# A change to a kernel

A Trainium2 kernel in raw Bass. Each change is traced through the code before it is run; then its result is given, and at the end why.

## The inputs

From the reference program:

~~~python
kernel_name = 'mk_adaln_d1_jaxref_r4_b2df3d'
~~~

The reference program's inputs, by name, type and shape:

~~~text
L0_attn_x: float32 [2, 2048, 256]
L0_attn_Wq: float32 [256, 256]
L0_attn_bq: float32 [256]
L0_attn_Aq: float32 [8, 256]
L0_attn_Bq: float32 [256, 8]
L0_attn_Wk: float32 [256, 256]
L0_attn_bk: float32 [256]
L0_attn_Ak: float32 [8, 256]
L0_attn_Bk: float32 [256, 8]
L0_attn_Wv: float32 [256, 256]
L0_attn_bv: float32 [256]
L0_attn_Av: float32 [8, 256]
L0_attn_Bv: float32 [256, 8]
L0_attn_Wo: float32 [256, 256]
L0_attn_bo: float32 [256]
L0_attn_Ao: float32 [8, 256]
L0_attn_Bo: float32 [256, 8]
L0_ffn_gate_w: float32 [8, 256]
L0_ffn_shared_gate: float32 [512, 256]
L0_ffn_shared_up: float32 [512, 256]
L0_ffn_shared_down: float32 [256, 512]
L0_ffn_r_gate: float32 [8, 512, 256]
L0_ffn_r_up: float32 [8, 512, 256]
L0_ffn_r_down: float32 [8, 256, 512]
L0_c: float32 [2, 256]
L0_wmod: float32 [256, 1536]
~~~

## The kernel

This version passes the check below. Parts that the changes do not touch are left out, as marked.

~~~python
from contextlib import ExitStack
import numpy as np
import concourse.bass as bass
from concourse import mybir
F32 = mybir.dt.float32
BF16 = mybir.dt.bfloat16
U32 = mybir.dt.uint32
ALU = mybir.AluOpType
ACT = mybir.ActivationFunctionType
AX = mybir.AxisListType
P = 128
B, S, D = 2, 2048, 256
H, DH = 16, 16
R = 8
LORA_SCALE = 2.0
F, E = 512, 8
T = B * S
HALF = D // P
FC = F // P
CH = 512
NCH = T // CH
CPB = S // CH
TPC = CH // P
NT = T // P
KT = S // P
NH = B * H
NTILE = NT + E - 1
NSLOT = NTILE * P
ZERO = 3
EPS = 1e-5
AHEAD = 2
HROWS = 4 * DH
LROWS = 2 * DH
HT = KT // 2
HS = S // 2
PAIRS = HT * CPB
LEAD = 12
UNITS = 2 * PAIRS
STACK = 16 * 8
LOWS = 16 * 6
MROWS = LOWS + 16 * 4
UQ = 2 * D // P
EARLY = 2 * CPB
SLOTS = 6
BESIDE = 8
TAGS = 4
XW = D + TAGS
RING = 3
TURN_AT = 2
NSC = 4
NX = 4
NB = 3
# ... lines 53 to 58 stand in the diff
class Region:
    def __init__(self, nc, start, end):
        self.nc, self.at, self.end = nc, start, end
    def __call__(self, name, shape, dt=F32):
        size = int(np.prod(shape[1:])) * (2 if dt == BF16 else 4)
        t = self.nc.alloc_sbuf_tensor_at(name, shape, dt, offset=self.at)
        self.at += -(-size // 32) * 32
        assert self.at <= self.end, name
        return t
class Steps:
    def __init__(self, eng, sem):
        self.eng, self.sem, self.count, self.loop = eng, sem, 0, None
    def __call__(self, ins):
        ins.then_inc(self.sem, 1)
        self.count += 1
        self.eng.wait_ge(self.sem, self.count if self.loop is None else self.loop + self.count)
    def turns(self, index, per):
        self.loop, self.first = index * per, self.count
    def close(self, trips, per):
        assert self.count == self.first + per, (self.count, self.first, per)
        self.count, self.loop = self.first + trips * per, None
class Ring:
    def __init__(self):
        self.place, self.released = {}, []
        count = {"dve": 0, "act": 0}
        for n in range(NH + 1):
            for m in range(PAIRS if n < NH else 0):
                for u in range(2):
                    self.add((n, m, u), "dve", count)
                if n and m == TURN_AT:
                    self.add((n - 1, "turned"), "act", count)
        self.add((NH - 1, "turned"), "act", count)
        self.total = count
    def add(self, what, engine, count):
        self.place[what] = len(self.released)
        count[engine] += 1
        self.released.append((engine, count[engine]))
    def bank(self, what):
        return 4 + self.place[what] % RING
    def made(self, what):
        return self.place[what] + 1
    def taken(self, what):
        return self.released[self.place[what]][1]
def buffers(name, shape, dt, region, n=2):
    return [region(f"{name}{i}", shape, dt) for i in range(n)]
def block_kernel(nc, io, out):
    with ExitStack() as ctx:
        def sem(name):
            return ctx.enter_context(nc.semaphore(name))
        ps = ctx.enter_context(nc.psum_tensor("ps", [P, 8, 512], F32))
# ... lines 109 to 111 left out
        o_dram = scratch("head_out", (NH, P, CH))
        rl_dram = scratch("inverse_sums", (NH * CPB, CH))
        n2_dram = scratch("n2_rows", (NCH, P, TPC, D))
        mod_dram = scratch("ffn_modulation", (B, 2, D))
        x1_dram = scratch("x1_rows", (NCH, P, TPC, D))
        xg_dram = scratch("biased_rows", (CPB, P, TPC, D))
        x2_dram = scratch("x2_rows", (T + P, D))
        xs_dram = scratch("sorted_in", (NSLOT, XW))
# ... lines 120 to 135 left out
        zero_row = held("zero_row", [P, XW])
        sums = held("sums", [P, CH])
        tags = held("tags", [P, NT + 1, TAGS])
        iotas = held("iotas", [P, E + NT + NTILE])
        stage_at = held.at
# ... lines 141 to 149 left out
        head_out = r("head_out_sb", [P, CH])
        prob_at = r.at
# ... lines 152 to 169 left out
        gtmp_at = r.at
        x_t = [v_all[:, KT + TPC * g:KT + TPC * (g + 1), :] for g in range(CPB)]
        x_t += [t[:] for t in buffers("x_t", [P, TPC, D], F32, r, CPB)]
        hT = buffers("hT", [P, HALF, CH], F32, r)
        qf = buffers("qf", [P, CH], F32, r, UQ)
        parts = buffers("parts", [P, 3, CH], BF16, r, SLOTS)
        stats = buffers("stats", [P, TPC, 6], F32, r)
        mv = r("mv", [P, NCH, TPC, 2])
        std = r("std", [P, NCH, TPC])
        r = Region(nc, r.at, queries_at)
# ... lines 180 to 183 left out
        rest = buffers("rest", [P, CH], F32, r, UQ)
        adapters_at = r.at
# ... lines 186 to 188 left out
        hT += [r(f"hT{n}", [P, HALF, CH]) for n in range(2, CPB)]
# ... lines 190 to 195 left out
        before = r("before", [P, P])
# ... lines 197 to 200 left out
        l_in = buffers("l_in", [P, HALF, CH], F32, r, CPB)
        o_in = buffers("o_in", [P, HALF, CH], F32, r, CPB)
        xg = buffers("xg", [P, TPC, D], F32, Region(nc, down_at, queries_at), CPB)
        o_first = buffers("o_first", [P, HALF, CH], F32, Region(nc, stage_at, stage_at + 4 * KT * D), CPB)
        r = Region(nc, stage_at, late_at)
        h2T = r("h2T", [P, HALF, T])
        after_h2T = r.at
        xg += [r(f"xg{g}", [P, TPC, D]) for g in range(CPB, NCH)]
        n2 = buffers("n2", [P, TPC, D], F32, r, NN2)
        after_n2 = r.at
        sgate = buffers("sgate", [P, CH], F32, r)
        hid = [r("hid0", [P, FC, CH])]
# ... lines 213 to 225 left out
        stats2 = buffers("stats2", [P, TPC, 6], F32, r)
        mv2 = r("mv2", [P, NCH, TPC, 2])
        std2 = r("std2", [P, NCH, TPC])
        shift2 = r("shift2", [P, NCH, TPC])
        xs = [r("xs0", [P, XW])]
        eout = buffers("eout", [P, D], F32, Region(nc, after_n2, after_n2 + 2 * 4 * CH), NX)
        r = Region(nc, after_h2T, after_n2)
        xr = buffers("xr", [P, TPC, D], F32, r)
        hid.append(r("hid1", [P, FC, CH]))
        ymod = r("ymod", [P, TPC, D])
        sc_x = buffers("sc_x", [P, XW], F32, r, NSC)
        xs += [r(f"xs{n}", [P, XW]) for n in range(1, NX)]
# ... lines 238 to 301 left out
        s_rl = sem("s_rl")
# ... lines 303 to 322 left out
        s_n2T = sem("s_n2T")
        s_h2T = sem("s_h2T")
# ... lines 325 to 329 left out
        s_route = sem("s_route")
        s_sig = sem("s_sig")
        s_scaled = sem("s_scaled")
        s_shifted = sem("s_shifted")
        s_scx = [sem(f"s_scx{u}") for u in range(NSC)]
        s_scat = [sem(f"s_scat{u}") for u in range(NSC)]
        s_xr = [sem(f"s_xr{u}") for u in range(2)]
# ... lines 337 to 341 left out
        s_x2st = [sem(f"s_x2st{u}") for u in range(2)]
# ... lines 343 to 366 left out
        rows = lambda dram, t, n: dram[bass.ds(t * P, n * P), :].rearrange("(t p) d -> p t d", p=P)
# ... lines 368 to 370 left out
        def moments(dve, step, g):
            dve.wait_ge(s_x[g], 16)
            for t in range(TPC):
# ... lines 374 to 376 left out
            for t in range(TPC):
                a = dve.bn_aggr(mv[:, g, t, :], stats[g % 2][:, t, :])
            a.then_inc(s_var, 1)
        def normalize(dve, step, g):
            dve.wait_ge(s_std, g + 1)
            step(dve.reciprocal(std[:, g, :], std[:, g, :]))
            for t in range(TPC):
# ... lines 384 to 386 left out
        def load_rows(eng, g):
            eng.dma_start(x_t[g], rows(io["x"], g * TPC, TPC)).then_inc(s_x[g], 16)
# ... lines 389 to 416 left out
        def adapt(pe, first):
            for m in range(first, first + 2):
# ... lines 419 to 422 left out
        def turn_chunk(pe, g):
            pe.wait_ge(s_norm, g + 1)
            wait(pe, s_hT, g)
            for k in range(HALF):
                for t in range(TPC):
# ... lines 428 to 442 left out
        def setup_vector(dve, step):
            def effective(first):
                dve.wait_ge(s_lora, first // 2 + 1)
                for m in range(first, first + 2):
# ... lines 447 to 487 left out
        def project_sync(sp):
            def store(g, *which):
                for o in which:
                    n, half = unit(g, o), o % 2
                    sp.wait_ge(s_qf_free, UQ + n + 1)
                    dst = qk_dram[o // 2].rearrange("s (b c) t -> c s b t", b=B)
                    b, j = g // CPB, g % CPB
                    sp.dma_start(dst[half * P:(half + 1) * P, :, b:b + 1, j * CH:(j + 1) * CH].squeeze(2),
                                 parts[n % SLOTS][:]).then_inc(s_parts[n % SLOTS], 16)
            for g in range(CPB):
                store(g, 0, 2)
            parts_stored(sp, EARLY)
            stack_high(sp, (0, 0), 0)
            store(0, 1)
            store(0, 3)
            stack_low(sp, (0, 0), 0)
            store(1, 1)
            stack_low(sp, (0, 0), 1)
            store(1, 3)
            stack_high(sp, (0, 1), 0)
            store(2, 1)
            stack_high(sp, (0, 1), 1)
            store(2, 3)
            stack_low(sp, (0, 1), 0)
            store(3, 1)
            stack_low(sp, (0, 1), 1)
            store(3, 3)
            for dst, src in late_loads:
                sp.dma_start(dst[:], src).then_inc(s_late, 16)
            for g in range(CPB, NCH - 1):
                store(g, *range(UQ))
            store(NCH - 1, 0, 1)
            maxima(sp, (0, 0))
            store(NCH - 1, 2, 3)
        def project_tensor(pe):
# ... lines 523 to 532 left out
            def modulation(c):
                wait(pe, s_mod, c - 1)
# ... lines 535 to 596 left out
        def project_scalar(act):
# ... lines 598 to 601 left out
            def modulate(g):
                act.wait_ge(s_xn_free, g + 1)
                wait(act, s_v, 1 + 2 * (g - CPB + 1))
# ... lines 605 to 609 left out
            def take(g, o):
                n = unit(g, o)
                slot, bank, scale = n % UQ, 2 + n % 2, 0.25 if o < 2 else 1.0
                act.wait_ge(s_unit, n + 1)
                act.wait_ge(s_qf_free, n + 1)
                act.activation(qf[slot][:], ps[:, bank, :], ACT.Identity, bias=bqk[:, o:o + 1], scale=scale)
                act.wait_ge(s_parts[n % SLOTS], 16 * (n // SLOTS + 1))
                act.activation(parts[n % SLOTS][:, 0, :], ps[:, bank, :], ACT.Identity, bias=bqk[:, o:o + 1],
                               scale=scale).then_inc(s_qbank_free, 1)
# ... lines 619 to 626 left out
            for g in range(CPB):
# ... lines 628 to 631 left out
                take(g, 0)
# ... lines 633 to 636 left out
                take(g, 2)
# ... lines 638 to 640 left out
            for g in range(CPB):
                if g == CPB - 1:
                    modulate(CPB)
                take(g, 1)
                if g:
                    middle(unit(g - 1, 3))
                take(g, 3)
# ... lines 648 to 651 left out
            for g in range(CPB, NCH - 1):
                modulate(g + 1)
                for o in range(UQ):
                    take(g, o)
                    middle(unit(g, o) - 1)
            for o in range(UQ):
                take(NCH - 1, o)
# ... lines 659 to 664 left out
        def project_vector(dve, step):
            dve.sem_inc(s_vbank_free, 1)
            def v(g, half):
                dve.wait_ge(s_v, 2 * g + half + 2)
                dve.tensor_tensor(v_all[:, TPC * g + 2 * half:TPC * g + 2 * half + 2, :],
# ... lines 670 to 693 left out
        def fill_ones(pool, step, p):
            for u in range(2):
                step(pool.memset(k_low[p][u * HROWS + LROWS:u * HROWS + LROWS + 2, :], 1.0))
        def project_gpsimd(pool, step):
            pool.sem_inc(s_qf_free, UQ)
            for p in range(NB):
                pool.sem_inc(s_mrows[p], 64)
                step(pool.memset(vs[p][:], 0.0))
                step(pool.memset(vs[p][:, :, DH:DH + 1], 1.0))
            fill_ones(pool, step, 0)
            pool.sem_inc(s_rows, 1)
            def remainder(n):
                pool.wait_ge(s_qbank_free, AHEAD + n + 1)
                pool.tensor_tensor(rest[n % UQ][:], qf[n % UQ][:], parts[n % SLOTS][:, 0, :],
                                   ALU.subtract).then_inc(s_rest, 1)
            def last_part(n):
                pool.wait_ge(s_mid, n + 1)
                pool.tensor_tensor(parts[n % SLOTS][:, 2, :], rest[n % UQ][:], parts[n % SLOTS][:, 1, :],
                                   ALU.subtract).then_inc(s_qf_free, 1)
            remainder(0)
            for n in range(1, EARLY):
                remainder(n)
                last_part(n - 1)
            last_part(EARLY - 1)
            for n in range(EARLY, UQ * NCH):
                remainder(n)
                if n > EARLY:
                    last_part(n - 1)
                if n == UQ * CPB + 3:
                    pool.wait_ge(s_vbank_free, 1 + 2 * CPB)
                    pool.wait_ge(s_qf_free, UQ + n)
                    fill_ones(pool, step, 1)
                    stage(pool, (0, 0))
                if n == UQ * NCH - 3:
                    split_maxima(pool, step, 0)
            last_part(UQ * NCH - 1)
        num = lambda h: NB * h[0] + h[1]
        nth = lambda h: h[0] + h[1] // NB
        buf = lambda h: h[1] % NB
        plus = lambda h, k: (h[0], h[1] + k)
        SUM_HEADS = ((0, H), (H, H + H // 2), (H + H // 2, NH))
        def sum_halves(part):
            first, last = (CPB * h for h in SUM_HEADS[part])
            n, w, at, col = last - first, CH // 2, (0, 0, P // 2)[part], (0, CH // 2, CH // 2)[part]
            return [(sums[at + h * n:at + (h + 1) * n, col:col + w], slice(first, last), slice(h * w, (h + 1) * w))
                    for h in range(2)]
        def fetch_sums(sp, part):
            sp.wait_ge(s_hstore, 16 * (SUM_HEADS[part][1] + 1))
            for dst, pairs, cols in sum_halves(part):
# ... lines 743 to 756 stand in the diff
            mine = slice(num(h) * DH, (num(h) + 1) * DH)
            for part in range(2):
                at = slice(u * HROWS + part * LROWS, u * HROWS + (part + 1) * LROWS)
                eng.dma_start(q_high[p][at, :], q_parts[0:2, mine, u * HS:(u + 1) * HS]).then_inc(done, 16)
                eng.dma_start(k_high[p][at, :], k_parts[part:part + 1].to_broadcast([2, B * D, S])[:, mine, :]
                              ).then_inc(done, 16)
        def stack_low(eng, h, u):
            p, q_parts, k_parts = buf(h), qk_dram[0], qk_dram[1]
            mine, first = slice(num(h) * DH, (num(h) + 1) * DH), u * HROWS
            eng.dma_start(q_low[p][first:first + LROWS, :], q_parts[0:3:2, mine, u * HS:(u + 1) * HS]
                          ).then_inc(s_mrows[p], 16)
            for n, part in enumerate((2, 0)):
                at = slice(first + n * DH, first + (n + 1) * DH)
                eng.dma_start(k_low[p][at, :], k_parts[part, mine, :]).then_inc(s_mrows[p], 16)
        def stack(eng, h):
            for u in range(2):
                stack_high(eng, h, u)
            for u in range(2):
                stack_low(eng, h, u)
        def maxima(sp, h):
            p = buf(h)
            sp.wait_ge(s_mb, num(h) + 1)
            for u in range(2):
                for m in range(2):
                    row = u * HROWS + LROWS + m
                    sp.dma_start(q_low[p][row:row + 1, :].rearrange("a (t c) -> a t c", t=HT),
                                 mb[p][u * HT:(u + 1) * HT, m, :]).then_inc(s_mrows[p], 16)
        def attend_sync(sp):
            parts_stored(sp, UQ * NCH)
            def head_store(h):
                sp.wait_ge(s_head, num(h) + 1)
                sp.dma_start(o_dram[bass.ds(num(h), 1)].squeeze(0), head_out[:]).then_inc(s_hstore, 16)
            def turn(h, last):
                if last >= 2:
                    sp.wait_ge(s_score, 2 * KT * num(h))
                    stack(sp, plus(h, 2))
                head_store(plus(h, -1))
                if last >= 1:
                    maxima(sp, plus(h, 1))
                prepare(num(h))
            def prepare(n):
                if n == X_AT - 1:
                    sp.wait_ge(s_gates, 1)
                    sp.dma_start(mod_dram.unsqueeze(0), rowmod[0:1, :, 1:3, :]).then_inc(s_modst, 16)
                if n == X_AT:
                    sp.wait_ge(s_modst, 16)
                    for b in range(B):
                        for v, k in ((0, 0), (0, 1), (1, 0), (1, 1)):
                            sp.dma_start(colffn[:, b, v, k:k + 1], mod_dram[b, v, k * P:(k + 1) * P].unsqueeze(1)
                                         ).then_inc(s_colffn, 16)
                    for c in range(CPB):
                        sp.dma_start(xg[c][:], rows(io["x"], (CPB + c) * TPC, TPC)).then_inc(s_xin, 16)
# ... lines 809 to 812 left out
                if n == XB_AT + 1:
                    sp.wait_ge(s_xgst, 16 * CPB)
                    for c in range(CPB):
                        sp.dma_start(xg[c][:], rows(io["x"], c * TPC, TPC)).then_inc(s_xin, 16)
                if n == FIRST_AT:
                    fetch_sums(sp, 0)
                if n == FIRST_AT + 1:
# ... lines 820 to 823 left out
                if n == FIRST_AT + 2:
                    store_inverse(sp, 0)
                if n == FIRST_AT + 3:
# ... lines 827 to 830 left out
                if n == NEXT_AT:
                    fetch_sums(sp, 1)
                if n == NEXT_AT + 2:
# ... lines 834 to 836 left out
                if n == NEXT_AT + 3:
# ... lines 838 to 852 left out
        def wait_for_places(pe, *items):
            before = [ring.released[ring.place[what] - RING] for what in items if ring.place[what] >= RING]
            for engine, semaphore in (("dve", s_ring), ("act", s_turned)):
                wait(pe, semaphore, max([n for e, n in before if e == engine], default=0))
        def max_pair(pe, h, m):
# ... lines 858 to 863 left out
            for u in range(2):
                mine = slice(u * HROWS, (u + 1) * HROWS)
                pe.matmul(ps[:, ring.bank((n, m, u)), :], q_high[p][mine, t * P:(t + 1) * P],
                          k_high[p][mine, c * CH:(c + 1) * CH], start=True, stop=True).then_inc(s_max, 1)
# ... lines 868 to 872 left out
        def attend_tensor(pe):
# ... lines 874 to 876 left out
            def scores(h, kt, i):
# ... lines 878 to 881 left out
                for n, (keys, queries) in enumerate(((k_high[p], q_high[p]), (k_low[p], q_low[p]))):
                    for u in range(2):
                        mine = slice(u * HROWS, u * HROWS + (LROWS + 2 if n else HROWS))
                        mm = pe.matmul(ps[:, 2 * i + u, :], keys[mine, kt * P:(kt + 1) * P],
                                       queries[mine, i * CH:(i + 1) * CH], start=(n == 0), stop=(n == 1))
                mm.then_inc(s_score, 1)
            def weigh(h, kt):
                if kt == 0:
                    pe.wait_ge(s_vs, num(h) + 1)
                    pe.wait_ge(s_head, num(h))
                pe.wait_ge(s_exp_free, AHEAD + 2 * KT * num(h) + 2 * kt + 2)
                for j in range(CPB):
                    mm = pe.matmul(ps[32 * j:32 * j + 32, 7, :], vs[buf(h)][:, kt, :],
                                   prob[:, kt % 2, j * CH:(j + 1) * CH], start=(kt == 0), stop=(kt == KT - 1))
                mm.then_inc(s_prob_free, 1)
            def turn(h, after):
                for kt in range(1, KT + 1 if after else KT):
                    this = (h, kt) if kt < KT else (plus(h, 1), 0)
                    following = (h, kt + 1) if kt + 1 < KT else (plus(h, 1), kt + 1 - KT)
                    first, who = LEAD + 2 * (kt - 1), plus(h, 1)
                    if first >= PAIRS:
                        first, who = first - PAIRS, plus(h, 2)
                    beside = after >= (1 if who == plus(h, 1) else 2)
                    scores(*this, 1)
                    if beside:
                        max_pair(pe, who, first)
                    if first == TURN_AT and num(who) <= NH:
                        turn_maxima(pe, plus(who, -1))
                    weigh(h, kt - 1)
                    if beside:
                        max_pair(pe, who, first + 1)
                    if after or kt + 1 < KT:
                        scores(*following, 0)
                if not after:
                    weigh(h, KT - 1)
            pe.wait_ge(s_rows, 1)
            for m in range(BESIDE, LEAD):
                max_pair(pe, (0, 1), m)
            pe.wait_ge(s_mod, 4)
            scores((0, 0), 0, 0)
            scores((0, 0), 0, 1)
            scores((0, 0), 1, 0)
            for n in range(NH):
                turn((0, n), min(NH - 1 - n, 2))
        def reduce_pair(dve, h, m):
            n, t, c = num(h), m // CPB, m % CPB
            for u in range(2):
                what = (n, m, u)
                at = u * HT + t
                dve.wait_ge(s_max, ring.made(what))
                dve.tensor_reduce(mx[n % 2][:, at, c:c + 1], ps[:, ring.bank(what), :], AX.X,
                                  ALU.max).then_inc(s_ring, 1)
        def negate(dve, n):
            dve.wait_ge(s_ring, ring.taken((n, PAIRS - 1, 1)))
            dve.tensor_reduce(mneg[:], mx[n % 2][:], AX.X, ALU.max, negate=True).then_inc(s_neg, 1)
        def attend_vector(dve, step):
            for n in range(1, NH):
                for m in range(BESIDE if n == 1 else 0, PAIRS):
# ... lines 940 to 949 stand in the diff
            act.wait_ge(s_max, ring.made(what))
            wait(act, s_mb, n)
            act.copy(turned_sb[:], ps[0:KT, ring.bank(what), 0:P]).then_inc(s_turned, 1)
        def attend_scalar(act):
            act.sem_inc(s_exp_free, AHEAD)
            act.sem_inc(s_hstore, 16)
            act.activation(std[:, 0, 0:1], eps[:, 0:1], ACT.Exp)
            act.wait_ge(s_qf_free, UQ + UQ * NCH)
            def exps(n, kt):
                act.wait_ge(s_prob_free, KT * n + kt + 1)
                for half in range(2):
                    act.wait_ge(s_score, 2 * KT * n + 2 * kt + half + 1)
                    act.activation(prob[:, kt % 2, :].rearrange("p (u c n) -> p u c n", u=2, c=2)[:, :, half, :],
                                   ps[:, 2 * half:2 * half + 2, :], ACT.Exp).then_inc(s_exp_free, 1)
            def head_copy(n):
                act.wait_ge(s_prob_free, AHEAD + KT * (n + 1))
                act.wait_ge(s_hstore, 16 * (n + 1))
                act.copy(head_out[:], ps[:, 7, :]).then_inc(s_head, 1)
            for n in range(NH):
                for kt in range(KT):
                    exps(n, kt)
                    if n and kt == 0:
                        head_copy(n - 1)
                    if n + 1 < NH and LEAD + 2 * (kt - 1) == PAIRS + TURN_AT:
                        take_turned(act, n + 1)
            head_copy(NH - 1)
        def stage(pool, h):
            n = num(h)
            pool.tensor_copy(vs[buf(h)][:, :, 0:DH],
                             v_all[:, bass.ds(n // H * KT, KT), bass.ds(n % H * DH, DH)]).then_inc(s_vs, 1)
        def split_maxima(pool, step, n):
            p = n % NB
            pool.wait_ge(s_turned, n + 1)
            pool.wait_ge(s_mrows[p], 64 + MROWS * (n // NB))
            step(pool.tensor_copy(mb[p][:, 0, :], turned_sb[:]))
            pool.tensor_tensor(mb[p][:, 1, :], turned_sb[:], mb[p][:, 0, :], ALU.subtract).then_inc(s_mb, 1)
        def attend_gpsimd(pool, step):
            pool.wait_ge(s_late, 16 * len(late_loads))
            pool.tensor_copy(zero_row[:, D:XW], tags[:, NT, :]).then_inc(s_ones, 1)
            pool.wait_ge(s_ones, 1)
            pool.wait_ge(s_vbank_free, 1 + 2 * NCH)
            padded = xs_dram.rearrange("(n p) d -> p n d", p=P)
            def zero(piece):
                pool.dma_start(padded[:, bass.ds(piece * ZERO, ZERO), :],
                               zero_row[:].unsqueeze(1).to_broadcast([P, ZERO, XW])).then_inc(s_zero, 16)
            def bias(turn, b):
                pool.wait_ge(s_xin, 16 * CPB * (turn + 1))
                for c in range(CPB):
                    hold(pool)
                    pool.tensor_tensor(xg[c][:], xg[c][:], gbo[:, bass.ds(b, 1), :].to_broadcast([P, TPC, D]),
                                       ALU.add).then_inc(s_xb, 1)
            def following(n):
# ... lines 1002 to 1004 left out
                if i < E and u == 0:
                    pool.dma_start(rgT[:, bass.ds(i, 1)], io["rgT"][:, bass.ds(i, 1)]).then_inc(s_expert, 16)
# ... lines 1007 to 1014 left out
            pool.dma_start(x2_dram[T:T + P, :], zero_row[:, 0:D]).then_inc(s_zero, 16)
# ... lines 1016 to 1025 left out
            for n in range(2, NH):
# ... lines 1027 to 1032 left out
                if n == FIRST_AT + 6:
# ... lines 1034 to 1037 left out
                if n == NEXT_AT + 6:
# ... lines 1039 to 1044 left out
        def load_heads(sp, dst, c, b, k, done):
            heads = o_dram[bass.ds(b * H + k * (H // HALF), H // HALF)]
            sp.dma_start(dst[:, k, :], heads[:, bass.ds(32 * c, 32), :][:, 0:DH, :]).then_inc(done, 16)
        def load_inverse(sp, c, b, k, done):
            inv = rl_dram.rearrange("(n j) t -> n j t", j=CPB)[bass.ds(b * H + k * (H // HALF), H // HALF)]
            sp.dma_start(l_in[c][:, k, :], inv[:, bass.ds(c, 1), :].to_broadcast([H // HALF, DH, CH])
                         ).then_inc(done, 16)
        def merge_sync(sp):
            def store_x1(g):
                sp.wait_ge(s_x1, g + 1)
                sp.dma_start(x1_dram[g], xg[g][:]).then_inc(s_x1st, 16)
            def store_n2(g):
                sp.wait_ge(s_n2, g + 1)
                sp.dma_start(n2_dram[g], n2[g % NN2][:]).then_inc(s_n2st[g % NN2], 16)
# ... lines 1059 to 1094 left out
        def gate_up(pe, g, fc):
            bank = GATE_BANK[fc % 2]
            pe.wait_ge(s_gu_free, FC * g + fc + 1)
            for w, at in ((wgT, bank), (wuT, bank + 1)):
                for k in range(HALF):
                    mm = pe.matmul(ps[:, at, :], w[:, k, fc * P:(fc + 1) * P],
                                   h2T[:, k, bass.ds(g * CH, CH)], start=(k == 0), stop=(k == 1))
# ... lines 1102 to 1110 left out
        def merge_tensor(pe):
# ... lines 1112 to 1116 left out
            def out_proj(g):
                o, w = (o_first[g], woT) if g < CPB else (o_in[g - CPB], woT1)
                pe.wait_ge(s_on, min(g + 1, CPB) if g < CPB else 2 * CPB)
                wait(pe, s_onlast, g - CPB + 1)
                wait(pe, s_x1, g - 1)
                for t in range(TPC):
# ... lines 1123 to 1126 left out
            def turn(g):
                pe.wait_ge(s_n2, g + 1)
                wait(pe, s_h2T, g)
                for k in range(HALF):
                    for t in range(TPC):
                        mm = pe.transpose(ps[:, 2 + k, t * P:(t + 1) * P], n2[g % NN2][:, t, k * P:(k + 1) * P],
                                          ident[:])
                mm.then_inc(s_n2T, 1)
            def route_logits(g):
                pe.wait_ge(s_h2T, g + 1)
                pe.wait_ge(s_lg, g + 1)
                for t in range(TPC):
                    for k in range(HALF):
                        at = g * CH + t * P
                        mm = pe.matmul(ps[:, 7, t * E:(t + 1) * E], h2T[:, k, at:at + P],
# ... lines 1142 to 1167 left out
        def merge_vector(dve, step):
# ... lines 1169 to 1176 left out
            def moments2(g):
                dve.wait_ge(s_x1, g + 1)
                for t in range(TPC):
                    st = dve.bn_stats(stats2[g % 2][:, t, :], xg[g][:, t, :])
                step(st)
                hold(dve)
                for t in range(TPC):
                    a = dve.bn_aggr(mv2[:, g, t, :], stats2[g % 2][:, t, :])
                a.then_inc(s_var2, 1)
            def factors(g):
                dve.wait_ge(s_std2, g + 1)
                step(dve.reciprocal(std2[:, g, :], std2[:, g, :]))
                dve.scalar_tensor_tensor(shift2[:, g, :], mv2[:, g, :, 0], -1.0, std2[:, g, :], ALU.mult,
                                         ALU.mult).then_inc(s_shift2, 1)
            dve.wait_ge(s_xb, NCH)
            dve.wait_ge(s_xg, 16 * CPB)
            residual(0)
            moments2(0)
            factors(0)
            invert(dve, 2)
            for g in range(1, NCH):
                residual(g)
                moments2(g)
                factors(g)
                if 2 <= g < NCH - 2:
                    divide(g - 2)
        def merge_scalar(act):
            act.sem_inc(s_lg, 1)
            def root2(g):
                act.wait_ge(s_var2, g + 1)
                act.activation(std2[:, g, :], mv2[:, g, :, 1], ACT.Sqrt, bias=eps[:, 0:1]).then_inc(s_std2, 1)
            def normalize2(g):
                act.wait_ge(s_shift2, g + 1)
                wait(act, s_n2st[g % NN2], 16 * (g // NN2))
                for t in range(TPC):
                    a = act.activation(n2[g % NN2][:, t, :], xg[g][:, t, :], ACT.Identity,
                                       bias=shift2[:, g, t:t + 1], scale=std2[:, g, t:t + 1])
                a.then_inc(s_n2, 1)
            def take(g):
                act.wait_ge(s_n2T, g + 1)
                b = g // CPB
                for k in range(HALF):
                    a = act.activation(h2T[:, k, g * CH:(g + 1) * CH], ps[:, 2 + k, :], ACT.Identity,
                                       bias=colffn[:, b, 0, k:k + 1], scale=colffn[:, b, 1, k:k + 1])
                a.then_inc(s_h2T, 1)
            def take_logits(g):
                act.wait_ge(s_lgp, g + 1)
                act.copy(logits[:, TPC * g:TPC * (g + 1), :].rearrange("p t e -> p (t e)"),
                         ps[:, 7, 0:TPC * E]).then_inc(s_lg, 1)
            act.activation(std[:, 0, 0:1], eps[:, 0:1], ACT.Sqrt)
            act.wait_ge(s_colffn, 16 * 4 * B)
# ... lines 1228 to 1238 stand in the diff
            for g in range(4, NCH):
                take(g - 2)
                root2(g)
                take_logits(g - 3)
                normalize2(g)
            shared_silu(act, 0, 0)
            take(6)
            take_logits(5)
            shared_silu(act, 0, 1)
            take(7)
            take_logits(6)
            shared_silu(act, 0, 2)
            take_logits(7)
            shared_silu(act, 0, FC - 1)
        def shared_hidden(dve, g, u, fc):
            dve.wait_ge(s_silu, FC * g + fc + 1)
            if fc == 0:
                wait(dve, s_y, g - 1)
            dve.tensor_tensor(hid[u][:, fc, :], sgate[fc % 2][:], ps[:, GATE_BANK[fc % 2] + 1, :],
                              ALU.mult).then_inc(s_gu_free, 1)
        def route_vector(dve, step):
            for fc in range(FC - 1):
                shared_hidden(dve, 0, 0, fc)
            by_tile = lambda a: a.unsqueeze(2).to_broadcast([P, NT, E])
            by_expert = lambda a: a.unsqueeze(1).to_broadcast([P, NT, E])
            less8, firsts, tiles = iotas[:, 0:E], iotas[:, E:E + NT], iotas[:, E + NT:E + NT + NTILE]
            dve.wait_ge(s_lg, NCH + 1)
            step(dve.tensor_reduce(rmax[:], logits[:], AX.X, ALU.max))
            step(dve.tensor_tensor(rt[:], logits[:], by_tile(rmax[:]), ALU.is_ge))
            step(dve.tensor_tensor(rt[:], rt[:], by_expert(less8), ALU.mult))
            step(dve.tensor_reduce(rix[:], rt[:], AX.X, ALU.min))
            dve.tensor_tensor(onehot[:], by_expert(less8), by_tile(rix[:]), ALU.is_equal).then_inc(s_oh, 1)
            shared_hidden(dve, 0, 0, FC - 1)
            merged(dve)
            dve.wait_ge(s_rank, 1)
            in_tile, totals = (ps[:, RANK_BANK, k * NT * E:(k + 1) * NT * E].rearrange("p (t e) -> p t e", e=E)
                               for k in range(2))
            a, b = ra, rb
            step(dve.tensor_copy(a[:], totals))
            for s in (1, 2, 4, 8, 16):
                dve.tensor_copy(b[:, 0:s, :], a[:, 0:s, :])
                step(dve.tensor_tensor(b[:, s:, :], a[:, s:, :], a[:, :NT - s, :], ALU.add))
                a, b = b, a
            step(dve.tensor_tensor(cmp8[:], a[:, NT - 1, :].unsqueeze(2).to_broadcast([P, E, NT]),
                                   firsts.unsqueeze(1).to_broadcast([P, E, NT]), ALU.is_gt))
            need, p, q, at = (segs[:, k, :] for k in range(4))
            step(dve.tensor_reduce(need, cmp8[:], AX.X, ALU.add))
            step(dve.tensor_copy(p, need))
            for s in (1, 2, 4):
                dve.tensor_copy(q[:, 0:s], p[:, 0:s])
                step(dve.tensor_tensor(q[:, s:], p[:, s:], p[:, :E - s], ALU.add))
                p, q = q, p
            step(dve.tensor_tensor(at, p, need, ALU.subtract))
            shared_hidden(dve, 1, 1, 0)
            step(dve.tensor_scalar(at, at, float(P), None, ALU.mult))
            step(dve.tensor_tensor(rt[:], a[:], totals, ALU.subtract))
            step(dve.tensor_tensor(rt[:], rt[:], in_tile, ALU.add))
            shared_hidden(dve, 1, 1, 1)
            step(dve.tensor_tensor(rt[:], rt[:], by_expert(at), ALU.add))
            step(dve.tensor_tensor(rt[:], rt[:], onehot[:], ALU.mult))
            step(dve.tensor_reduce(rix[:], rt[:], AX.X, ALU.add))
            dve.tensor_copy(slot[:], rix[:])
            step(dve.tensor_tensor(tcmp[:], tiles.unsqueeze(2).to_broadcast([P, NTILE, E]),
                                   p.unsqueeze(1).to_broadcast([P, NTILE, E]), ALU.is_ge))
            step(dve.tensor_reduce(tile_f[:], tcmp[:], AX.X, ALU.add))
            dve.tensor_scalar(tile_e[:], tile_f[:], float(E - 1), None, ALU.min).then_inc(s_route, 1)
        def route_scalar(act):
# ... lines 1306 to 1354 stand in the diff
            for t in range(NT + 2):
                if t < NT:
                    scale(t)
                if 1 <= t <= NT:
                    shift(t - 1)
                if t >= 2:
                    scatter(t - 2)
        def shared_tensor(pe):
            def down(g, u):
                pe.wait_ge(s_gu_free, AHEAD + FC * (g + 1))
                for t in range(TPC):
                    for fc in range(FC):
                        mm = pe.matmul(ps[:, DOWN_BANK[u] + t // 2, t % 2 * D:(t % 2 + 1) * D],
                                       hid[u][:, fc, t * P:(t + 1) * P],
                                       wdT[:, fc, :], start=(fc == 0), stop=(fc == FC - 1))
                mm.then_inc(s_y, 1)
            def gate_up_all(g):
                for fc in range(FC):
                    gate_up(pe, g, fc)
            with pe.Fori(0, NCH // 2 - 1) as i:
                for u in range(2):
                    gate_up_all(2 * i + u + 1)
                    down(2 * i + u, u)
            gate_up_all(NCH - 1)
            down(NCH - 2, 0)
            down(NCH - 1, 1)
        def shared_silu(act, g, fc):
            act.wait_ge(s_gu, FC * g + fc + 1)
            act.wait_ge(s_gu_free, FC * g + fc + 1)
            act.activation(sgate[fc % 2][:], ps[:, GATE_BANK[fc % 2], :], ACT.Silu).then_inc(s_silu, 1)
        def shared_scalar(act):
            route_scalar(act)
            with act.Fori(1, NCH) as g:
                for fc in range(FC):
                    shared_silu(act, g, fc)
        def shared_vector(dve, step):
            def hidden(g, u):
                for fc in range(FC):
                    shared_hidden(dve, g, u, fc)
            def residual(g, u, nth, b):
                dve.wait_ge(s_y, g + 1)
                step(dve.tensor_tensor(ymod[:], ps[:, DOWN_BANK[u]:DOWN_BANK[u] + 2, :].rearrange(
                                           "p c (t d) -> p (c t) d", d=D),
                                       rowmod[:, bass.ds(b, 1), 3, :].to_broadcast([P, TPC, D]), ALU.mult))
                dve.wait_ge(s_xr[u], 16 * (nth + 1))
                dve.tensor_tensor(xr[u][:], xr[u][:], ymod[:], ALU.add).then_inc(s_x2, 1)
                dve.wait_ge(s_x2, g + 2)
            dve.sem_inc(s_x2, 1)
            for fc in range(2, FC):
                shared_hidden(dve, 1, 1, fc)
            with dve.Fori(0, NCH // 2 - 1) as i:
# ... lines 1406 to 1418 left out
        def turns(eng, turn, lead, step=None):
# ... lines 1420 to 1422 left out
            with eng.Fori(0, trips - 1) as i:
# ... lines 1424 to 1434 left out
        def routed_load(sp, k):
            u = tbuf(k)
            wait(sp, s_xs_free, tnum(k) - NX + 1)
            wait(sp, s_sel, tnum(k) - NX + 1)
            sp.dma_start(xs[u][:], xs_dram[bass.ds(tnum(k) * P, P), :]).then_inc(s_xs[u], 16)
        def routed_sync(sp):
            with sp.Fori(1, NTILE // NX) as i:
# ... lines 1442 to 1447 left out
        def routed_tensor(pe):
            pe.wait_ge(s_expert, 16 * E)
            pe.wait_ge(s_expert_late, 32 * E)
            def turn_in(k):
                pe.wait_ge(s_xsc, tnum(k) + 1)
                wait(pe, s_xsT, tnum(k))
# ... lines 1454 to 1463 left out
            def gate(k):
# ... lines 1465 to 1468 left out
                wait(pe, s_esig, tnum(k) - 1)
                gate_or_up(k, gate_w, egate_bank(k), s_egate)
            def up(k):
                pe.wait_ge(s_up_w, tnum(k) + 1)
                wait(pe, s_ehT, tnum(k) - 1)
                gate_or_up(k, up_w, eup_bank(k), s_eup)
            def down(k):
# ... lines 1476 to 1478 left out
                wait(pe, s_eout, tnum(k) - 1)
                for c in range(FC):
                    mm = pe.matmul(ps[:, 6 + u, 0:D], ehT[u][:, c, :], rdT[:, bass.ds(e, 1), c, :].squeeze(1),
                                   start=(c == 0), stop=(c == FC - 1))
                mm.then_inc(s_ey, 1)
            def expert_of(k):
                return pe.value_load(tile_e[0:1, bass.ds(tnum(k), 1)], min_val=0, max_val=E - 1)
# ... lines 1486 to 1495 left out
        def routed_scalar(act):
            def silu(k):
                u = pair(k)
                act.wait_ge(s_egate, tnum(k) + 1)
                wait(act, s_ehT, tnum(k) - 1)
                act.activation(esig[u][:].rearrange("p c n -> p (c n)"), ps[:, egate_bank(k), :],
                               ACT.Silu).then_inc(s_esig, 1)
            def weights(k):
                u = pair(k)
                e = act.value_load(tile_e[0:1, bass.ds(tnum(k), 1)], min_val=0, max_val=E - 1)
                wait(act, s_egate, tnum(k) - 1)
                act.copy(gate_w[u][:], rgT[:, bass.ds(e, 1)].squeeze(1)).then_inc(s_gate_w, 1)
                wait(act, s_eup, tnum(k) - 1)
                act.copy(up_w[u][:], ruT[:, bass.ds(e, 1)].squeeze(1)).then_inc(s_up_w, 1)
# ... lines 1510 to 1514 left out
            act.wait_ge(s_route, 1)
# ... lines 1516 to 1518 left out
        def routed_vector(dve, step, last_residual):
# ... lines 1520 to 1524 left out
            def rows_in(k):
                dve.wait_ge(s_xs_free, tnum(k) + 1)
                wait(dve, s_eup, tnum(k) - 1)
                dve.tensor_copy(xsT[pair(k)][:].rearrange("p c n -> p (c n)"), ps[:, 0, 0:D]).then_inc(s_xsT, 1)
            def hidden(k):
# ... lines 1530 to 1532 left out
                wait(dve, s_ey, tnum(k) - 1)
                dve.tensor_tensor(ehT[u][:].rearrange("p c n -> p (c n)"), esig[u][:].rearrange("p c n -> p (c n)"),
                                  ps[:, eup_bank(k), :], ALU.mult).then_inc(s_ehT, 1)
            def select(k):
                u, flag = pair(k), xs[tbuf(k)][:, D + 2:D + 4]
                wait(dve, s_eout, tnum(k) - 1)
# ... lines 1539 to 1541 left out
            def index(k):
                u = tbuf(k)
                wait(dve, s_ost[u], 16 * tnth(k))
                dve.tensor_copy(cix[u][:], xs[u][:, D + 1:D + 2]).then_inc(s_ix, 1)
            def take(k):
                dve.wait_ge(s_ey, tnum(k) + 1)
                dve.wait_ge(s_sel, tnum(k) + 1)
                dve.wait_ge(s_ix, tnum(k) + 1)
                dve.tensor_tensor(eout[tbuf(k)][:], ps[:, 6 + pair(k), 0:D], gsel[pair(k)][:],
                                  ALU.mult).then_inc(s_eout, 1)
# ... lines 1552 to 1556 left out
            def turn(k):
# ... lines 1558 to 1567 left out
                if this:
                    take(this)
# ... lines 1570 to 1573 left out
        def routed_gpsimd(pool):
            for u in range(2):
                pool.wait_ge(s_x2st[u], 16 * NCH // 2)
            def gather(k):
                u = tbuf(k)
                pool.wait_ge(s_ix, tnum(k) + 1)
                wait(pool, s_out, tnum(k) - NX + 1)
                hold(pool)
                pool.indirect_dma_start(x2_in[u][:], None, x2_dram, bass.IndirectOffsetOnAxis(cix[u][:, 0:1], 0)
                                        ).then_inc(s_x2in[u], 16)
            def scatter(k):
                u = tbuf(k)
                before_k = (k[0], k[1] - 1)
                wait(pool, s_ost[tbuf(before_k)], 16 * (tnth(before_k) + 1))
                pool.wait_ge(s_out, tnum(k) + 1)
                hold(pool)
                pool.indirect_dma_start(out, bass.IndirectOffsetOnAxis(cix[u][:, 0:1], 0), eout[u][:], None
# ... lines 1591 to 1639 left out
def laid_out(a):
# ... lines 1641 to 1645 left out
    at = lambda n: a["L0_attn_" + n]
    ffn = lambda n: a["L0_ffn_" + n]
    token = (np.arange(P)[:, None] + P * np.arange(NT + 1))[:, :, None]
    return {
        "x": at("x").reshape(T, D),
        "cT": a["L0_c"].T.reshape(HALF, P, B).transpose(1, 0, 2),
        "wmod": a["L0_wmod"].reshape(HALF, P, 6 * D).transpose(1, 0, 2),
        "loA": np.stack([at("A" + n) for n in names], 1),
        "loB": np.stack([at("B" + n).T for n in names], 1),
        "wT": np.stack([by_rows(at("W" + n)) for n in names], 1),
        "bqk": np.concatenate([at("bq").reshape(HALF, P), at("bk").reshape(HALF, P)]).T,
        "bv": at("bv"),
        "bo": at("bo"),
# ... lines 1659 to 1684 left out
~~~

## The check

Each version is built for the chip and then run in the instruction-level simulator with its race detector on. The run must end, and the outputs must be finite and agree with the reference within bounds. A version can fail by a data race, a semaphore race, a deadlock, NaN or inf, wrong values, a read of memory that it has not written, or a refusal by the build. The simulator fills memory that was never written with NaN and refuses most reads of bytes that still belong to an earlier tile. The race detector takes semaphore waits and drains, with what follows from them, as order. Queue order serves between TensorE's matmuls and transposes, except in the row-tile case below; on another engine it does not order a compute instruction's write after an earlier compute instruction's read, whatever the distance. It also counts as data races, when nothing orders them, two engines on one PSUM bank and 32-partition quadrant, reads included; two matmuls from different row tiles of one tiling mode into one bank and quadrant; and two Pool instructions in which different Q7 cores both read or both write the same 16 partitions, the cores being counted from each operand's start partition. A wait on an engine's compute instruction covers its earlier compute instructions. Most reads of SBUF or PSUM bytes last written under another tensor's name are refused, padding included.

## Change 1, to the kernel above

~~~diff
--- before.py
+++ after.py
@@ -53,6 +53,7 @@
 NN2 = 3
 X_AT, XB_AT = 2, 4
 FIRST_AT, NEXT_AT = 17, 24
+PIECES = 8
 def wait(eng, semaphore, n):
     if not isinstance(n, int) or n > 0:
         eng.wait_ge(semaphore, n)
@@ -743,14 +744,15 @@
                 sp.dma_start(dst, o_dram.rearrange("n (j r) t -> (n j) r t", r=32)[pairs, DH, cols]
                              ).then_inc(s_sums, 16)
         def store_inverse(sp, part):
-            sp.wait_ge(s_rl, part + 1)
+            sp.wait_ge(s_rl, PIECES * (part + 1))
             for src, pairs, cols in sum_halves(part):
                 sp.dma_start(rl_dram[pairs, cols], src).then_inc(s_rlst, 16)
-        def invert(dve, part):
+        def invert(dve, part, first=0, last=PIECES):
             at, col = ((0, P), (0, P // 2), (P // 2, P))[part], (0, CH // 2, CH // 2)[part]
-            mine = sums[at[0]:at[1], col:col + CH // 2]
+            w = CH // 2 // PIECES
+            mine = sums[at[0]:at[1], col + first * w:col + last * w]
             dve.wait_ge(s_sums, 32 * (part + 1))
-            dve.reciprocal(mine, mine).then_inc(s_rl, 1)
+            dve.reciprocal(mine, mine).then_inc(s_rl, last - first)
         def stack_high(eng, h, u, done=None):
             done = done or s_stack[buf(h)]
             p, q_parts, k_parts = buf(h), qk_dram[0], qk_dram[1]
@@ -940,10 +942,8 @@
                     reduce_pair(dve, (0, n), m)
                     if m == 0:
                         negate(dve, n - 1)
-                    if m == 0 and n == FIRST_AT + 3:
-                        invert(dve, 0)
-                    if m == 0 and n == NEXT_AT + 3:
-                        invert(dve, 1)
+                    if m % 4 == 0 and n in (FIRST_AT + 3, NEXT_AT + 3):
+                        invert(dve, int(n == NEXT_AT + 3), m // 4, m // 4 + 1)
             negate(dve, NH - 1)
         def take_turned(act, n):
             what = (n, "turned")
@@ -1228,11 +1228,11 @@
             root2(0)
             normalize2(0)
             root2(1)
+            take(0)
             normalize2(1)
-            take(0)
             root2(2)
+            take(1)
             normalize2(2)
-            take(1)
             root2(3)
             take_logits(0)
             normalize2(3)
@@ -1306,49 +1306,53 @@
             act.wait_ge(s_oh, 1)
             act.activation(tags[:, 0:NT, 0], rmax[:], ACT.Sigmoid).then_inc(s_sig, 1)
         def shared_sync(sp):
-            sp.wait_ge(s_route, 1)
-            def load(g, u):
-                sp.dma_start(xr[u][:], x1_dram[bass.ds(g, 1)].squeeze(0)).then_inc(s_xr[u], 16)
-            def token_rows(i, u):
-                wait(sp, s_scat[u], 16 * i)
-                sp.dma_start(sc_x[u][:, 0:D], n2_dram[bass.ds(i, 1), :, u, :].squeeze(0)).then_inc(s_scx[u], 16)
-            for u in range(NSC):
-                token_rows(0, u)
-            load(0, 0)
-            load(1, 1)
-            def store(g, u):
+            def load(g):
+                wait(sp, s_x2st[g % 2], 16 * (g // 2))
+                sp.dma_start(xr[g % 2][:], x1_dram[g]).then_inc(s_xr[g % 2], 16)
+            def token_rows(g):
+                for u in range(NSC):
+                    wait(sp, s_scat[u], 16 * g)
+                    sp.dma_start(sc_x[u][:, 0:D], n2_dram[g, :, u, :]).then_inc(s_scx[u], 16)
+            def store(g):
                 sp.wait_ge(s_x2, g + 2)
-                sp.dma_start(rows(x2_dram, g * TPC, TPC), xr[u][:]).then_inc(s_x2st[u], 16)
-            with sp.Fori(0, NCH // 2 - 1) as i:
-                for u in range(2):
-                    for v in range(NSC):
-                        token_rows(2 * i + u + 1, v)
-                    store(2 * i + u, u)
-                    sp.wait_ge(s_x2st[u], 16 * (i + 1))
-                    load(2 * i + u + 2, u)
-            for v in range(NSC):
-                token_rows(NCH - 1, v)
-            store(NCH - 2, 0)
+                sp.dma_start(rows(x2_dram, g * TPC, TPC), xr[g % 2][:]).then_inc(s_x2st[g % 2], 16)
+            sp.wait_ge(s_n2T, NCH)
+            token_rows(0)
+            load(0)
+            load(1)
+            token_rows(1)
+            for g in range(3):
+                token_rows(2 * g + 2)
+                store(g)
+                load(g + 2)
+                token_rows(2 * g + 3)
+            store(3)
+            load(5)
             for u in range(NSC):
                 sp.wait_ge(s_scat[u], 16 * (NT // NSC))
             for n in range(NX):
                 routed_load(sp, (0, n))
-            store(NCH - 1, 1)
+            store(4)
+            load(6)
+            store(5)
+            load(7)
+            store(6)
+            store(7)
         def scatter_gpsimd(pool, step):
-            pool.wait_ge(s_route, 1)
-            pool.wait_ge(s_sig, 1)
             pool.wait_ge(s_zero, 16 * (NTILE // ZERO + 1))
             def scale(t):
                 u, b = t % NSC, t // KT
                 pool.wait_ge(s_scx[u], 16 * (t // NSC + 1))
-                pool.tensor_copy(sc_x[u][:, D:XW], tags[:, t, :])
                 pool.tensor_tensor(sc_x[u][:, 0:D], sc_x[u][:, 0:D], rowmod[:, b, 2, :], ALU.mult).then_inc(s_scaled, 1)
             def shift(t):
                 u, b = t % NSC, t // KT
+                wait(pool, s_sig, 1 - t)
                 pool.wait_ge(s_scaled, t + 1)
+                pool.tensor_copy(sc_x[u][:, D:XW], tags[:, t, :])
                 pool.tensor_tensor(sc_x[u][:, 0:D], sc_x[u][:, 0:D], rowmod[:, b, 1, :], ALU.add).then_inc(s_shifted, 1)
             def scatter(t):
                 u = t % NSC
+                wait(pool, s_route, 1 - t)
                 pool.wait_ge(s_shifted, t + 1)
                 pool.indirect_dma_start(xs_dram, bass.IndirectOffsetOnAxis(slot[:, t:t + 1], 0), sc_x[u][:],
                                         None).then_inc(s_scat[u], 16)
~~~

### Trace

1. Hunks in order.
- `PIECES = 8` is a new constant.
- `store_inverse` waits `s_rl` for `PIECES * (part + 1)`. `invert` takes a column range of `sums` and adds `last - first` to `s_rl`.
- `attend_vector` calls `invert` at every fourth `m` of heads 20 and 27.
- `merge_scalar` moves `take(0)` before `normalize2(1)` and `take(1)` before `normalize2(2)`. These touch `h2T`, `n2`, PSUM banks 2 and 3, and `s_n2T`.
- `shared_sync` is unrolled. Its first wait changes from `s_route` to `s_n2T` at 8, and loads, token rows and stores are reordered.
- `scatter_gpsimd` moves the waits on `s_sig` and `s_route` into `shift` and `scatter`, and the `tags` copy into `shift`.

2. Pieces of `invert`. PAIRS = 8 * 4 = 32, so `m % 4 == 0` gives m = 0, 4, ..., 28 and pieces 0 to 7. w = 256 // 8 = 32 columns. Part 0 covers columns 0:32 up to 224:256 on 128 partitions. Part 1 covers 256:288 up to 480:512 on partitions 0:64. `invert(dve, 2)` uses the defaults, takes all 256 columns on partitions 64:128, and adds 8. `s_rl` therefore reaches 8, 16, 24, which are the three values `store_inverse` asks for. The eight increments come from one engine, and a wait covers the earlier ones.

3. Is an increment of 8 on a VectorE instruction legal? The printed code uses `sem_inc(s_mrows[p], 64)` and `then_inc` of 16 for DMAs. The Trainium skill's overview says compute semaphores increment by 1, without stating a refusal of larger amounts. This stays a small risk of refusal.

4. Can SP hang at `prepare(19)`, which now needs piece 7 of head 20? In `turn(19)`, SP first runs `maxima(sp, plus(h, 1))`, which waits `s_mb` at 21. That comes from `split_maxima` for head 20, which needs the turned maxima. The ring puts `(20, "turned")` after every reduction of head 20. VectorE has passed m = 28 of head 20 by then. The order closes it, and part 1 would follow the same pattern at head 27 (its `store_inverse` call is not printed).

5. Could a later fetch fill `s_sums` early for the pieces? `fetch_sums(sp, 1)` runs at head 24, after SP passed `s_rl >= 8`, so all part-0 pieces have already waited. The columns are disjoint as well.

6. ScalarE order. `take(0)` waits `s_n2T >= 1`, from `turn(0)` on TensorE, which waits `s_n2 >= 1` from `normalize2(0)`. `normalize2(0)` is still earlier. VectorE's `factors(1)` needs `root2(1)`, also still earlier. `take(1)` needs `turn(1)`, which needs `s_n2 >= 2` and `s_h2T >= 1`; both precede it now. Only `normalize2(1)` and `normalize2(2)` moved later, so a cycle would need TensorE to require `s_n2 >= 2` before `turn(0)` or `s_n2 >= 3` before `turn(1)`, and no printed line does. The call order in lines 1142 to 1167 is not visible.

7. Does the earlier `take` overwrite `o_first`? `h2T` starts at `stage_at`, as `o_first[0]` does. `take(0)` writes its first 2048 bytes for k = 0. `out_proj(0)` reads them before residual 0 and hence before `turn(0)`, whose completion is what `take(0)` waits for. `take(1)` writes the second 2048 bytes of the same buffer, also already read. `normalize2(3)` reuses n2[0] after `take(0)` saw `turn(0)` finish. No race arises here.

8. What lies under the buffers SP now fills earlier? From `after_h2T`: xr0 and xr1 take 0 to 8 KiB, over xg4 and xg5. hid1 takes 8 to 16 KiB, ymod 16 to 20 KiB, and `sc_x` 20480 to 24704 bytes, over n2[1] and n2[2]. `s_n2T >= 8` covers TensorE reads through `turn(7)`; by `s_n2 >= 8` it covers ScalarE's `normalize2(7)`, and through `s_shift2` VectorE's moments. All engine accesses of xg4, xg5 and n2 are therefore closed.

9. The DMA reads of those bytes remain: `store_x1(4)` and `store_x1(5)` from xg, and the last n2 stores, as well as the DRAM rows read back. Does something still order their completion? `s_n2T` does not imply `s_x1st` or the last `s_n2st`; the skill's DMA page says that placement on one queue is no order. SP issued these stores itself, and its lines 1059 to 1094 are left out, as is `merged`, which VectorE calls before `s_route`. If SP waited for its stores only through `s_route`, this could be a race. The printed lines do not settle that, so it stays the chief doubt. For n2_dram[0], `normalize2(3)` waits `s_n2st[0]` at 16, which the new wait inherits.

10. Pool, t = 0. `scale(0)` waits `s_scx[0]` at 16 and multiplies. At t = 1, `shift(0)` waits `s_sig` at 1 and `s_scaled` at 1, copies `tags` into columns 256:260, then adds. At t = 2, `scatter(0)` waits `s_route` at 1 and `s_shifted` at 1, which covers the copy as an earlier Pool instruction. For t >= 1, `1 - t` is at most 0 and `wait` emits nothing, but Pool already passed both values. At t = 4, `scale(4)` needs `s_scx[0]` at 32; SP's `token_rows(1)` issues that only after `s_scat[0]` at 16, so rewriting the tags is ordered behind the scatter's read. The last scatter is 31.

11. Does SP deadlock? `token_rows(1)` needs scatters 0 to 3, which need `s_route`; loads 0 and 1 are already issued. VectorE reaches `s_route` through hidden stages fed by TensorE and ScalarE. `store(0)` needs `s_x2 >= 2`, that is residual 0, using load 0. The loop covers token rows 2 to 7, stores 0 to 2 and loads 2 to 4, then `store(3)` and `load(5)`. `load(4)` waits `s_x2st[0]` at 32, met by stores 0 and 2; `load(5)` waits `s_x2st[1]` at 32, met by 1 and 3.

12. The tail. `s_scat[u]` at 128 needs scatters 28 to 31, whose token rows are issued. The four `routed_load` calls have non-positive wait counts. `load(6)` needs stores 0, 2 and 4 at 48; `load(7)` needs 1, 3 and 5. Residual 6 gets load 6 before `store(6)`. `store(7)` still follows the first routed loads, as a late residual may require. xs1 to xs3 share no bytes with xr, hid1, ymod or sc_x, so loading them before store 4 is harmless. `n2_dram[g, :, u, :]` is [128, 256], matching `sc_x[u][:, 0:D]`.

13. Weighing. No printed line gives a certain fault. The riskiest access is the early `sc_x` and `xr` fill: the engine side is closed by `sp.wait_ge(s_n2T, NCH)`, while the completion of SP's own stores rests on unprinted lines. A lost store wait could be a data race; the increment by 8 is a lesser doubt. The forecast is a pass.

Verdict before the run: it passes the check (chance of passing: 70 in 100).

### Result

The version passed the check. It also gave the right result on a Trainium2 chip.

## Why change 1 passed

A near version failed with a data race:

~~~text
RaceCondition: Single-core race (core 0)
WRITE(sc_x0_192) without proper synchronization with prior op READ(n21_157) which is PE instruction #8617, but this WRITE is only synchronized with PE instructions through #8592. The current op is SDMA packets on HWDGE queue of SP (qSPDynamicHW) engines 0,1,2,3,4,5,6,7,8,9,10,11,12,13,14,15 (#761 on engine 0).
Prior Instruction I-12865 :  PE Matmult wait:S[s_h2T]>=7 out=[dt.float32@ps_set+1024:[[4096, 128], [1, 128]]] in=[dt.float32@ident_49_set:[[128, 128], [1, 128]], dt.float32@n21_157_set:[[1024, 128], [1, 128]]] start_tensor_calc=True stop_tensor_calc=True is_transpose=True tile_size=(128, 128) tile_position=(0, 0) 
[cut]
~~~

From that version to this one:

~~~diff
--- before.py
+++ after.py
@@ -1317,4 +1317,5 @@
                 sp.wait_ge(s_x2, g + 2)
                 sp.dma_start(rows(x2_dram, g * TPC, TPC), xr[g % 2][:]).then_inc(s_x2st[g % 2], 16)
+            sp.wait_ge(s_n2T, NCH)
             token_rows(0)
             load(0)
~~~

The riskiest place is SP's early fill of `sc_x`. By the region layout, `sc_x` begins 20480 bytes past `after_h2T`, exactly where `n2[1]` begins. Chunk 7 uses `n2[7 % 3]`, the same buffer, so `token_rows(0)` may write only after `turn(7)` on TensorE has read it.

The old order came from `sp.wait_ge(s_route, 1)`. VectorE raises `s_route` after `dve.wait_ge(s_lg, NCH + 1)`, which needs `take_logits(7)`, behind `take(7)` and so behind `turn(7)`. The change drops that wait from SP and puts `sp.wait_ge(s_n2T, NCH)` in its place. The last transpose of `turn(7)` brings `s_n2T` to 8, and a wait on a compute instruction covers that engine's earlier compute instructions.

The near version lacks only this line. Its message names the pair: an SP DMA writes `sc_x0_192` while a TensorE transpose, waiting `s_h2T` at 7, reads `n21_157`. That is `turn(7)`, instruction #8617, with the write ordered only through #8592.

The rule, from the check and the message, is that a write needs a path of waits or drains from another engine's earlier reads of the same bytes. `s_n2T` at 8 also carries `s_n2` and `s_shift2` at 8, so ScalarE's and VectorE's uses are ordered too. The printed `normalize2` waits on `s_n2st` cover SP's n2 stores 0 to 4; no printed line waits for the later n2 stores or the x1 stores.

The trace in hindsight. The forecast was right. Step 8 decided it: `sc_x` lies over `n2[1]` and the start of `n2[2]`, and `s_n2T` at 8 covers `turn(7)`. The near version's message names that pair. 

Step 9 left SP's x1 stores and last n2 stores open because their waits are not printed. The simulator pass settles that the checker found them ordered; the right result on the chip shows no harm in that run but does not show which line orders them. Step 3's doubt over `then_inc(s_rl, last - first)` with 8 is settled: the build took it and the run was right. Step 6 also rested on an unprinted TensorE call order, and no deadlock came.

To carry over. When a change replaces a late semaphore wait with an earlier one ahead of DMA writes into reused SBUF bytes, lay out both regions in bytes and check that the new wait still covers the last reader of the old buffer.
